# A change to a kernel

A Trainium2 kernel in Tile for eight cores. Each change is traced through the code before it is run; then its result is given, and at the end why.

## The inputs

From the reference program:

~~~python
kernel_name = 'mk_early_fusion_d1_tok_img512_r4_6033d2'
~~~

The reference program's inputs, by name, type and shape, before any split over the cores:

~~~text
x: bfloat16 [64, 3, 224, 224]
txt: bfloat16 [64, 128, 128]
L0_tok_W: bfloat16 [128, 2352]
L0_tok_b: bfloat16 [128]
L0_tok_class_token: bfloat16 [1, 128]
L0_tok_pos_embed: bfloat16 [65, 128]
L0_attn_W_qkv: bfloat16 [128, 256]
L0_attn_gn_qkv_scale: bfloat16 [256]
L0_attn_gn_qkv_bias: bfloat16 [256]
L0_attn_rel_emb: bfloat16 [32, 511]
L0_attn_gn_out_scale: bfloat16 [128]
L0_attn_gn_out_bias: bfloat16 [128]
L0_ffn_Wg: bfloat16 [128, 8]
L0_ffn_W1: bfloat16 [8, 128, 512]
L0_ffn_b1: bfloat16 [8, 512]
L0_ffn_W2: bfloat16 [8, 512, 128]
L0_ffn_b2: bfloat16 [8, 128]
~~~

## The kernel

This version passes the check below.

~~~python
import numpy as np
import ml_dtypes
from concourse import mybir, bass
AF = mybir.ActivationFunctionType
ALU = mybir.AluOpType
AX = mybir.AxisListType
F32 = mybir.dt.float32
I32 = mybir.dt.int32
BF = mybir.dt.bfloat16
L = 193
NT = 25
LI = 200
TK = 97
def input_shard_spec():
    A = ("core_a", "core_b", "hbm")
    return {"x": (A, None, None, None), "txt": (A, None, None)}
def _consts():
    p = np.arange(128)[:, None]
    n = np.arange(128)[None, :]
    ident = (p == n).astype(np.float32)
    cmat = ident - 1.0 / 128
    onesm = np.full((128, 128), 1.0 / 128, np.float32)
    maskq = (np.arange(16)[None, :] == p // 8).astype(np.float32)
    maskz = ((p % 8) == (n % 8)).astype(np.float32)
    fold = np.zeros((128, 2, 32), np.float32)
    onesp = np.zeros((128, 2, 32), np.float32)
    for hh in range(2):
        onesp[:, hh, hh * 16:hh * 16 + 16] = 1.0
        fold[np.arange(128), hh, hh * 16 + np.arange(128) // 8] = 1.0
    msub = ident.copy()
    msub[0, :] = -1.0
    msub[:, 0] = 0.0
    cb = np.concatenate([ident, cmat, onesm, maskq, maskz, fold.reshape(128, 64),
                         onesp.reshape(128, 64), msub], axis=1)
    g8 = (p // 8 == n // 8) / 8.0
    g4 = (p // 4 == n // 4) / 4.0
    h = (n % 64) // 8
    d = n % 8
    selq = (p == h * 16 + 8 + d).astype(np.float32)
    selk = (p == h * 16 + d).astype(np.float32)
    cf = np.concatenate([g8, g4, selq, selk], axis=1).astype(np.float32)
    return cb.astype(ml_dtypes.bfloat16), cf
def kernel(tc, ins, outs):
    nc = tc.nc
    out = outs[0]
    V, S, G, T = nc.vector, nc.scalar, nc.gpsimd, nc.tensor
    cb_np, cf_np = _consts()
    cb_d = nc.inline_tensor(cb_np, name="cbf16")
    hot_np = np.zeros((8, 8, 128), np.float32)
    hot_np[np.arange(8), np.arange(8), 0] = 1.0
    hot_d = nc.inline_tensor(hot_np.astype(ml_dtypes.bfloat16), name="hotrow")
    cf_d = nc.inline_tensor(cf_np, name="cf32")
    with tc.sbuf_pool(name="cst", bufs=1) as cst, \
         tc.sbuf_pool(name="wk", bufs=1) as wk, \
         tc.tile_pool(name="dr", bufs=1, space=bass.MemoryType.DRAM) as dr, \
         tc.psum_pool(name="pa", bufs=3) as pa, \
         tc.psum_pool(name="ph", bufs=2) as ph, \
         tc.psum_pool(name="po", bufs=1) as po:
        def atile(shape, dt=F32):
            return pa.tile(shape, dt, name="a", tag="a")
        def htile(shape, dt=F32):
            return ph.tile(shape, dt, name="h", tag="h")
        su_cm = tc.sbuf_pool(name="su", bufs=1)
        su = su_cm.__enter__()
        Wn = su.tile([128, 2352], BF, name="Wn")
        xt = [su.tile([84, 2, 8, 224], BF, name=f"xt{p}") for p in range(4)]
        txt = su.tile([128, 8, 128], BF, name="txt")
        cb = cst.tile([128, cb_np.shape[1]], BF, name="cb")
        cf = cst.tile([128, 512], F32, name="cf")
        wn = cst.tile([128, 8, 32], BF, name="wn")
        pos = cst.tile([65, 128], BF, name="pos")
        pr = cst.tile([16, 128], BF, name="pr")
        RX = cst.tile([128, 217], BF, name="RX")
        RV0 = cst.tile([128, 16, LI], BF, name="RV0")
        RV1 = cst.tile([65, 16, LI], BF, name="RV1")
        W1 = su.tile([128, 8, 512], BF, name="W1")
        W2 = cst.tile([128, 32, 128], BF, name="W2")
        b1 = su.tile([8, 512], BF, name="b1")
        hot = su.tile([8, 8, 128], BF, name="hot")
        wg = cst.tile([128, 8], BF, name="wg")
        rel = ins["L0_attn_rel_emb"]
        nc.sync.dma_start(out=Wn[:], in_=ins["L0_tok_W"][:, :])
        def load_x(p, eng):
            for b in range(2):
                for c in range(3):
                    eng.dma_start(out=xt[p][28 * c:28 * c + 28, b],
                                  in_=ins["x"][2 * p + b, c].rearrange("(y i) w -> i y w", i=28))
        S.dma_start(out=cb[:], in_=cb_d[:, :])
        load_x(0, nc.sync)
        S.dma_start(out=pos[:], in_=ins["L0_tok_pos_embed"][:, :])
        S.dma_start(out=txt[:, 0:2], in_=ins["txt"][0:2].rearrange("b t c -> t b c"))
        S.dma_start(out=wn[:], in_=ins["L0_attn_W_qkv"][:].rearrange("c (h t) -> c h t", h=8))
        S.dma_start(out=cf[:], in_=cf_d[:, :])
        G.dma_start(out=pr[0:1, :], in_=ins["L0_tok_class_token"][:, :])
        G.dma_start(out=pr[1:2, :], in_=ins["L0_tok_b"][:].unsqueeze(0))
        for r, nm in ((2, "L0_attn_gn_qkv_scale"), (4, "L0_attn_gn_qkv_bias")):
            v = ins[nm][:].rearrange("(o h t) -> o h t", o=1, h=8)
            dst = pr[r:r + 1, :].rearrange("o (h t) -> o h t", h=8)
            G.dma_start(out=dst[:, :, 0:8], in_=v[:, :, 8:16])
            G.dma_start(out=dst[:, :, 8:16], in_=v[:, :, 0:8])
            G.dma_start(out=pr[r + 1:r + 2, :].rearrange("o (h t) -> o h t", h=8), in_=v[:, :, 16:32])
        G.dma_start(out=pr[6:7, :], in_=ins["L0_attn_gn_out_scale"][:].unsqueeze(0))
        G.dma_start(out=pr[7:8, :], in_=ins["L0_attn_gn_out_bias"][:].unsqueeze(0))
        G.dma_start(out=pr[8:16, :], in_=ins["L0_ffn_b2"][:, :])
        for s in range(8):
            S.dma_start(out=RX[16 * s:16 * s + 16, :],
                        in_=bass.AP(tensor=rel, offset=25 * s, ap=[[511, 16], [1, 217]]))
        load_x(1, nc.sync)
        nc.sync.dma_start(out=txt[:, 2:8], in_=ins["txt"][2:8].rearrange("b t c -> t b c"))
        load_x(2, nc.sync)
        nc.sync.dma_start(out=RV0[:], in_=bass.AP(tensor=rel, offset=16 * 511, ap=[[1, 128], [511, 16], [1, LI]]))
        nc.sync.dma_start(out=RV1[:], in_=bass.AP(tensor=rel, offset=16 * 511 + 128, ap=[[1, 65], [511, 16], [1, LI]]))
        load_x(3, nc.sync)
        nc.sync.dma_start(out=W1[:], in_=ins["L0_ffn_W1"][:].rearrange("e d f -> d e f"))
        nc.sync.dma_start(out=b1[:], in_=ins["L0_ffn_b1"][:, :])
        nc.sync.dma_start(out=hot[:], in_=hot_d[:, :, :])
        nc.sync.dma_start(out=W2[:], in_=ins["L0_ffn_W2"][:].rearrange("e (k f) d -> f (e k) d", f=128))
        nc.sync.dma_start(out=wg[:], in_=ins["L0_ffn_Wg"][:, :])
        o = 0
        ident = cb[:, o:o + 128]; o += 128
        cmat = cb[:, o:o + 128]; o += 128
        onesm = cb[:, o:o + 128]; o += 128
        maskq = cb[:, o:o + 16]; o += 16
        maskz = cb[:, o:o + 128]; o += 128
        fold = cb[:, o:o + 64].rearrange("p (k m) -> p k m", k=2); o += 64
        onesp = cb[:, o:o + 64].rearrange("p (k m) -> p k m", k=2); o += 64
        msub = cb[:, o:o + 128]; o += 128
        g8, g4, selq, selk = (cf[:, 128 * k:128 * k + 128] for k in range(4))
        eps5 = cst.tile([128, 1], F32, name="eps5")
        eps4 = cst.tile([128, 1], F32, name="eps4")
        G.memset(eps5[:], 1e-5)
        G.memset(eps4[:], 1e-4)
        hT = [cst.tile([128, 2, 194], BF, name=f"hT{p}") for p in range(4)]
        LREL = [cst.tile([128, 16, LI], BF, name=f"LREL{k}") for k in range(2)]
        LQK = [cst.tile([128, 16, LI], BF, name=f"LQK{p}") for p in range(2)]
        QQ = [cst.tile([128, L], BF, name=f"QQ{p}") for p in range(4)]
        KR = [cst.tile([128, L], BF, name=f"KR{p}") for p in range(4)]
        VP0 = [cst.tile([128, 2, 8, 32], BF, name=f"VP0{p}") for p in range(4)]
        VP1 = [cst.tile([65, 2, 8, 32], BF, name=f"VP1{p}") for p in range(4)]
        for k in range(2):
            V.memset(LREL[k][:].rearrange("p a b -> p (a b)").bitcast(F32), 0.0)
        for p in range(4):
            G.memset(VP0[p][:], 0.0)
            G.memset(VP1[p][:], 0.0)
            if p < 2:
                G.memset(LQK[p][:, :, L:LI], 0.0)
            G.memset(hT[p][:, :, L:194], 0.0)
        maskqf = cst.tile([128, 16, L], BF, name="maskqf")
        G.tensor_copy(maskqf[:], maskq.unsqueeze(2).to_broadcast([128, 16, L]))
        wA = cst.tile([128, 8, 16], BF, name="wA")
        wV = cst.tile([128, 8, 16], BF, name="wV")
        wQ = cst.tile([128, 8, 8], BF, name="wQ")
        wK = cst.tile([128, 8, 8], BF, name="wK")
        G.tensor_copy(wA[:, :, 0:8], wn[:, :, 8:16])
        G.tensor_copy(wA[:, :, 8:16], wn[:, :, 0:8])
        G.tensor_copy(wV[:], wn[:, :, 16:32])
        G.tensor_copy(wQ[:], wn[:, :, 0:8])
        G.tensor_copy(wK[:], wn[:, :, 8:16])
        scr = [dr.tile([2, 128, L], BF, name=f"scr{p}") for p in range(4)]
        PT = cst.tile([128, 16], F32, name="PT")
        posT = cst.tile([128, 65], F32, name="posT")
        ps = atile([128, 1024], BF)
        T.transpose(ps[:, 0:16], pr[:], ident[0:16, 0:16])
        T.transpose(ps[:, 16:81], pos[:], ident[0:65, 0:65])
        V.tensor_copy(PT[:], ps[:, 0:16])
        V.tensor_copy(posT[:], ps[:, 16:81])
        gos, gob = PT[:, 6:7], PT[:, 7:8]
        b2c = cst.tile([128, 1], F32, name="b2c")
        V.tensor_reduce(out=b2c[:], in_=PT[:, 8:16], axis=AX.X, op=ALU.add)
        V.tensor_scalar(out=b2c[:], in0=b2c[:], scalar1=2.0, scalar2=None, op0=ALU.mult)
        WT = su.tile([84, 28, 128], BF, name="WT")
        Wv = Wn[:].rearrange("h (q j) -> h q j", j=28)
        for k in range(2):
            wp = htile([128, 2, 1024], BF)
            for j in range(14):
                T.transpose(wp[0:84, j // 7, 128 * (j % 7):128 * (j % 7) + 128], Wv[:, :, 14 * k + j], ident)
            for q in range(2):
                eng = V.tensor_copy if q == 0 else S.copy
                eng(WT[:, 14 * k + 7 * q:14 * k + 7 * q + 7, :],
                    wp[0:84, q, 0:896].rearrange("p (j h) -> p j h", j=7))
        def prep(p):
            h = hT[p]
            tp = atile([128, 1024], BF)
            for b in range(2):
                T.transpose(tp[:, 128 * b:128 * b + 128], txt[:, 2 * p + b, :], ident)
            S.copy(h[:, :, 65:L], tp[:, 0:256].rearrange("p (b t) -> p b t", b=2))
            pt = atile([128, 2, 64])
            xv = xt[p][:].rearrange("q b y (w j) -> q (b y) w j", j=28)
            for j in range(28):
                T.matmul(pt[:].rearrange("h b (y w) -> h (b y) w", w=8), lhsT=WT[:, j, :], rhs=xv[:, :, :, j],
                         start=(j == 0), stop=(j == 27))
            V.scalar_tensor_tensor(out=h[:, :, 1:65], in0=pt[:], scalar=PT[:, 1:2],
                                   in1=posT[:, 1:65].unsqueeze(1).to_broadcast([128, 2, 64]),
                                   op0=ALU.add, op1=ALU.mult)
            V.tensor_tensor(out=h[:, :, 0:1], in0=PT[:, 0:1].unsqueeze(1).to_broadcast([128, 2, 1]),
                            in1=posT[:, 0:1].unsqueeze(1).to_broadcast([128, 2, 1]), op=ALU.mult)
            yield
            hc = atile([128, 2, L])
            T.matmul(hc[:], lhsT=cmat, rhs=h[:, :, 0:L], start=True, stop=True)
            sq = su.tile([128, 2, L], BF, name="sq", tag="sq", bufs=1)
            S.activation(sq[:], hc[:], AF.Square)
            va = atile([128, 2, L])
            T.matmul(va[:], lhsT=onesm, rhs=sq[:], start=True, stop=True)
            rs = su.tile([128, 2, L], F32, name="rs", tag="rs", bufs=1)
            S.activation(rs[:], va[:], AF.Ln, bias=eps5[:])
            S.activation(rs[:], rs[:], AF.Exp, scale=-0.5)
            xl = su.tile([128, 2, L], BF, name="xl", tag="xl", bufs=2)
            V.tensor_tensor(out=xl[:], in0=hc[:], in1=rs[:], op=ALU.mult)
            yield
            av = htile([128, 2, 512])
            T.matmul(av[:, 0, 0:386].rearrange("p (b t) -> p b t", b=2), lhsT=wA[:].rearrange("c h e -> c (h e)"), rhs=xl[:], start=True, stop=True)
            T.matmul(av[:, 1, 0:386].rearrange("p (b t) -> p b t", b=2), lhsT=wV[:].rearrange("c h e -> c (h e)"), rhs=xl[:, :, ::-1], start=True, stop=True)
            qk = atile([128, 2, L])
            for b in range(2):
                T.matmul(qk[64 * b:64 * b + 64, 0], lhsT=wQ[:].rearrange("c h e -> c (h e)"), rhs=xl[:, b, :], start=True, stop=True)
            for b in range(2):
                T.matmul(qk[64 * b:64 * b + 64, 1], lhsT=wK[:].rearrange("c h e -> c (h e)"), rhs=xl[:, b, ::-1], start=True, stop=True)
            st = wk.tile([128, 4, 6], F32, name="st", tag="st", bufs=2)
            mv = wk.tile([128, 4, 3], F32, name="mv", tag="mv", bufs=2)
            for k in range(4):
                V.bn_stats(out=st[:, k], in_=av[:, k // 2, L * (k % 2):L * (k % 2) + L])
            for k in range(4):
                V.bn_aggr(out=mv[:, k, 0:2], in_=st[:, k])
            V.tensor_tensor(out=mv[:, :, 2], in0=mv[:, :, 0], in1=mv[:, :, 0], op=ALU.mult)
            gp = atile([128, 64])
            T.matmul(gp[:, 0:12], lhsT=g8, rhs=mv[:].rearrange("p a b -> p (a b)"), start=True, stop=True)
            gs = wk.tile([128, 4, 3], F32, name="gs", tag="gs", bufs=2)
            V.tensor_copy(gs[:].rearrange("p a b -> p (a b)"), gp[:, 0:12])
            vg = wk.tile([128, 4], F32, name="vg", tag="vg", bufs=2)
            m2 = wk.tile([128, 4], F32, name="m2", tag="m2", bufs=2)
            V.tensor_tensor(out=m2[:], in0=gs[:, :, 0], in1=gs[:, :, 0], op=ALU.mult)
            V.tensor_tensor(out=vg[:], in0=gs[:, :, 1], in1=gs[:, :, 2], op=ALU.add)
            V.tensor_tensor(out=vg[:], in0=vg[:], in1=m2[:], op=ALU.subtract)
            S.activation(vg[:], vg[:], AF.Ln, bias=eps4[:])
            S.activation(vg[:], vg[:], AF.Exp, scale=-0.5)
            ac = wk.tile([128, 4, 2], F32, name="ac", tag="ac", bufs=2)
            V.tensor_tensor(out=ac[:, :, 0].rearrange("p (k b) -> p k b", k=2), in0=vg[:].rearrange("p (k b) -> p k b", k=2),
                            in1=PT[:, 2:4].unsqueeze(2).to_broadcast([128, 2, 2]), op=ALU.mult)
            V.tensor_tensor(out=m2[:], in0=gs[:, :, 0], in1=ac[:, :, 0], op=ALU.mult)
            V.tensor_tensor(out=ac[:, :, 1].rearrange("p (k b) -> p k b", k=2),
                            in0=PT[:, 4:6].unsqueeze(2).to_broadcast([128, 2, 2]),
                            in1=m2[:].rearrange("p (k b) -> p k b", k=2), op=ALU.subtract)
            gq = atile([128, 64])
            T.matmul(gq[:, 0:4], lhsT=selq, rhs=ac[:, 0:2].rearrange("p a b -> p (a b)"), start=True, stop=True)
            T.matmul(gq[:, 4:8], lhsT=selk, rhs=ac[:, 0:2].rearrange("p a b -> p (a b)"), start=True, stop=True)
            aq = wk.tile([128, 2, 2], F32, name="aq", tag="aq", bufs=2)
            gqv = gq[:, 0:8].rearrange("p (q b c) -> p q b c", q=2, b=2)
            V.tensor_copy(aq[0:64], gqv[0:64, :, 0])
            V.tensor_copy(aq[64:128], gqv[64:128, :, 1])
            yield
            qn = su.tile([128, 2, L], BF, name="qn", tag="qn", bufs=2)
            for b in range(2):
                V.tensor_scalar(out=qn[:, b], in0=av[:, 0, L * b:L * b + L], scalar1=ac[:, b, 0:1], scalar2=ac[:, b, 1:2],
                                op0=ALU.mult, op1=ALU.add)
            nc.sync.dma_start(out=scr[p][:].rearrange("b c t -> c b t"), in_=qn[:])
            S.activation(QQ[p][:], qk[:, 0], AF.Identity, bias=aq[:, 0, 1:2], scale=aq[:, 0, 0:1])
            V.tensor_scalar(out=KR[p][:], in0=qk[:, 1], scalar1=aq[:, 1, 0:1], scalar2=aq[:, 1, 1:2], op0=ALU.mult, op1=ALU.add)
            vn = su.tile([128, 2, L], BF, name="vn", tag="vn", bufs=2)
            for b in range(2):
                S.activation(vn[:, b], av[:, 1, L * b:L * b + L], AF.Identity, bias=ac[:, 2 + b, 1:2], scale=ac[:, 2 + b, 0:1])
            vp = atile([128, 4, 128], BF)
            for b in range(2):
                T.transpose(vp[:, b], vn[:, b, 0:128], ident)
                T.transpose(vp[0:65, 2 + b], vn[:, b, 128:L], ident)
            for b in range(2):
                for (dst, src) in ((VP0[p], vp[:, b]), (VP1[p], vp[0:65, 2 + b])):
                    for hh in range(2):
                        V.tensor_copy(dst[:, b].rearrange("p (g k) m -> p g k m", k=2)[:, :, hh, 16 * hh:16 * hh + 16],
                                      src.rearrange("p (g k d) -> p g k d", k=2, d=16)[:, :, hh])
            yield
        def fill(p):
            for s in range(8):
                ni = min(25, L - 25 * s)
                nc.sync.dma_start(out=LREL[p % 2][16 * s:16 * s + 16, :, 25 * s:25 * s + ni],
                                  in_=scr[p][:, :, 25 * s:25 * s + ni].rearrange("b (h e) t -> e (b h) t", e=16))
            V.tensor_tensor(out=LQK[p % 2][:, :, 0:L], in0=QQ[p][:].unsqueeze(1).to_broadcast([128, 16, L]), in1=maskqf[:], op=ALU.mult)
        def attn_logits(p, LS):
            lrel = LREL[p % 2][:].rearrange("p n i -> p (n i)").rearrange("p (n a) -> p n a", a=NT)
            lqk = LQK[p % 2][:].rearrange("p n i -> p (n i)").rearrange("p (n a) -> p n a", a=NT)
            for g in range(13):
                n = min(2, NT - 2 * g)
                ps = atile([128, 2, L])
                for k in range(n):
                    a = 2 * g + k
                    T.matmul(ps[:, k], lhsT=lrel[:, :, a], rhs=RX[:, a:a + L], start=True, stop=False)
                    T.matmul(ps[:, k], lhsT=lqk[:, :, a], rhs=KR[p][:], start=False, stop=True)
                mx = wk.tile([128, 2], F32, name="mx", tag="mx", bufs=3)
                V.tensor_reduce(out=mx[:, 0:n], in_=ps[:, 0:n], axis=AX.X, op=ALU.max)
                V.tensor_tensor(out=LS[:, 2 * g:2 * g + n], in0=ps[:, 0:n],
                                in1=mx[:, 0:n].unsqueeze(2).to_broadcast([128, n, L]), op=ALU.subtract)
                yield
        def attn_exp(LS, E):
            for lo, hi in ((0, 8), (8, 16), (16, NT)):
                S.activation(E[:, lo:hi].rearrange("p a j -> p (a j)"), LS[:, lo:hi].rearrange("p a j -> p (a j)"), AF.Exp)
        rv0 = RV0[:].rearrange("p d u -> p (d u)").rearrange("p (n a) -> p n a", a=NT)
        rv1 = RV1[:].rearrange("p d u -> p (d u)").rearrange("p (n a) -> p n a", a=NT)
        def newton(v, n, np_):
            y = wk.tile([128, 8], F32, name="ny", tag="ny", bufs=2)
            t = wk.tile([128, 8], F32, name="nt", tag="nt", bufs=2)
            Y, Tm = y[0:np_, 0:n], t[0:np_, 0:n]
            V.tensor_scalar(out=Tm.bitcast(I32), in0=v.bitcast(I32), scalar1=1, scalar2=None, op0=ALU.logical_shift_right)
            V.tensor_scalar(out=Y.bitcast(I32), in0=Tm.bitcast(I32), scalar1=-1.0, scalar2=float(0x5F3759DF), op0=ALU.mult, op1=ALU.add)
            for _ in range(3):
                V.tensor_tensor(out=Tm, in0=Y, in1=Y, op=ALU.mult)
                V.scalar_tensor_tensor(out=Tm, in0=Tm, scalar=-0.5, in1=v, op0=ALU.mult, op1=ALU.mult)
                V.scalar_tensor_tensor(out=Y, in0=Tm, scalar=1.5, in1=Y, op0=ALU.add, op1=ALU.mult)
            return y
        def attn_out(p, E, h2, wt):
            ET0 = wk.tile([128, NT, 128], BF, name="ET0", tag="ET0")
            ET1 = wk.tile([65, NT, 128], BF, name="ET1", tag="ET1")
            Z = wk.tile([128, NT, 128], BF, name="Z", tag="Z")
            for q in range(7):
                n = min(4, NT - 4 * q)
                ep = atile([128, 8, 128], BF)
                for k in range(n):
                    T.transpose(ep[:, k], E[:, 4 * q + k, 0:128], ident)
                    T.transpose(ep[0:65, 4 + k], E[:, 4 * q + k, 128:L], ident)
                V.tensor_copy(ET0[:, 4 * q:4 * q + n], ep[:, 0:n])
                V.tensor_copy(ET1[:, 4 * q:4 * q + n], ep[0:65, 4:4 + n])
                yield
                wp = atile([128, 4, 128])
                for k in range(n):
                    a = 4 * q + k
                    T.matmul(wp[:, k], lhsT=rv0[:, :, a], rhs=ET0[:, a], start=True, stop=False)
                    T.matmul(wp[:, k], lhsT=rv1[:, :, a], rhs=ET1[:, a], start=False, stop=True)
                V.tensor_tensor(out=Z[:, 4 * q:4 * q + n], in0=wp[:, 0:n],
                                in1=maskz.unsqueeze(1).to_broadcast([128, n, 128]), op=ALU.mult)
                yield
            st = wk.tile([128, 2, 6], F32, name="st2", tag="st2", bufs=2)
            mv = wk.tile([128, 2, 3], F32, name="mv2", tag="mv2", bufs=2)
            O = wk.tile([128, 2, LI], F32, name="O", tag="O", bufs=1)
            for b in range(2):
                av = atile([128, 512])
                for r, c0 in ((0, 0), (1, LI)):
                    for kc in range(3 if r == 0 else 2):
                        for hh in range(2):
                            for g in range(4):
                                h = 2 * g + hh
                                bh = b * 8 + h
                                if kc == 2:
                                    lhsT, src = fold[:, hh], Z
                                elif r == 0:
                                    lhsT, src = (VP0[p][:, b, h], ET0) if kc == 0 else (VP1[p][:, b, h], ET1)
                                else:
                                    lhsT, src = (onesp[:, hh], ET0) if kc == 0 else (onesp[0:65, hh], ET1)
                                T.matmul(av[32 * g:32 * g + 32, c0:c0 + LI].rearrange("p (s a) -> p a s", a=NT),
                                         lhsT=lhsT, rhs=src[:, :, 8 * bh:8 * bh + 8],
                                         start=(r == 0 and kc == 0 and hh == 0), stop=True,
                                         skip_group_check=True, tile_position=(0, 32 * g))
                rc = wk.tile([128, LI], F32, name="rc", tag="rc", bufs=2)
                V.reciprocal(out=rc[:], in_=av[:, LI:2 * LI])
                V.tensor_tensor(out=O[:, b], in0=av[:, 0:LI], in1=rc[:], op=ALU.mult)
                V.bn_stats(out=st[:, b], in_=O[:, b, 0:L])
                V.bn_aggr(out=mv[:, b, 0:2], in_=st[:, b])
                yield
            V.tensor_tensor(out=mv[:, :, 2], in0=mv[:, :, 0], in1=mv[:, :, 0], op=ALU.mult)
            gp = atile([128, 64])
            T.matmul(gp[:, 0:6], lhsT=g4, rhs=mv[:].rearrange("p a b -> p (a b)"), start=True, stop=True)
            gs = wk.tile([128, 2, 3], F32, name="gs2", tag="gs2", bufs=2)
            V.tensor_copy(gs[:].rearrange("p a b -> p (a b)"), gp[:, 0:6])
            vg = wk.tile([128, 2], F32, name="vg2", tag="vg2", bufs=2)
            m2 = wk.tile([128, 2], F32, name="m22", tag="m22", bufs=2)
            V.tensor_tensor(out=m2[:], in0=gs[:, :, 0], in1=gs[:, :, 0], op=ALU.mult)
            V.tensor_tensor(out=vg[:], in0=gs[:, :, 1], in1=gs[:, :, 2], op=ALU.add)
            V.scalar_tensor_tensor(out=vg[:], in0=vg[:], scalar=1e-4, in1=m2[:], op0=ALU.add, op1=ALU.subtract)
            y = newton(vg[:], 2, 128)
            av_ = wk.tile([128, 2], F32, name="ga", tag="ga", bufs=2)
            cv_ = wk.tile([128, 2], F32, name="gc", tag="gc", bufs=2)
            V.tensor_scalar(out=av_[:], in0=y[:, 0:2], scalar1=gos, scalar2=None, op0=ALU.mult)
            V.tensor_tensor(out=m2[:], in0=gs[:, :, 0], in1=av_[:], op=ALU.mult)
            V.tensor_scalar(out=cv_[:], in0=m2[:], scalar1=-1.0, scalar2=gob, op0=ALU.mult, op1=ALU.add)
            yield
            tmp = wk.tile([128, 2, L], F32, name="tmp", tag="tmp", bufs=1)
            for b in range(2):
                V.tensor_scalar(out=tmp[:, b], in0=O[:, b, 0:L], scalar1=av_[:, b:b + 1], scalar2=cv_[:, b:b + 1], op0=ALU.mult, op1=ALU.add)
            V.tensor_tensor(out=h2[:, :, 0:L], in0=tmp[:], in1=hT[p][:, :, 0:L], op=ALU.add)
            V.memset(h2[:, :, L:194], 0.0)
            yield
            tp = atile([128, 4, 128], BF)
            lg = po.tile([128, 64], F32, name="lg", tag="o")
            for b in range(2):
                for k in range(2):
                    T.transpose(tp[0:TK, 2 * b + k], h2[:, b, k::2], ident)
                    T.matmul(lg[0:TK, 8 * (2 * b + k):8 * (2 * b + k) + 8], lhsT=h2[:, b, k::2], rhs=wgc[:], start=True, stop=True)
            st4 = wk.tile([128, 4, 6], F32, name="st4", tag="st4", bufs=2)
            mv4 = wk.tile([128, 4, 2], F32, name="mv4", tag="mv4", bufs=2)
            t8 = wk.tile([128, 4, 8], F32, name="t8", tag="t8", bufs=2)
            for k in range(4):
                V.bn_stats(out=st4[0:TK, k], in_=tp[0:TK, k])
            for k in range(4):
                V.bn_aggr(out=mv4[0:TK, k], in_=st4[0:TK, k])
            for k in range(4):
                V.max(out=t8[0:TK, k], in_=lg[0:TK, 8 * k:8 * k + 8])
            vv = wk.tile([128, 4], F32, name="vv", tag="vv", bufs=2)
            V.tensor_scalar(out=vv[0:TK], in0=mv4[0:TK, :, 1], scalar1=1e-5, scalar2=None, op0=ALU.add)
            y = newton(vv[0:TK], 4, TK)
            dl = wk.tile([128, 4], F32, name="dl", tag="dl", bufs=2)
            V.tensor_tensor(out=dl[0:TK], in0=t8[0:TK, :, 0], in1=t8[0:TK, :, 1], op=ALU.subtract)
            V.tensor_tensor(out=dl[0:TK], in0=dl[0:TK], in1=y[0:TK, 0:4], op=ALU.mult)
            th = wk.tile([128, 4], F32, name="th", tag="th", bufs=2)
            S.activation(th[0:TK], dl[0:TK], AF.Tanh, scale=0.5)
            rp = wk.tile([128, 2, 4], F32, name="rp", tag="rp", bufs=2)
            for i, sg in ((0, 0.5), (1, -0.5)):
                V.tensor_scalar(out=rp[0:TK, i], in0=th[0:TK], scalar1=sg, scalar2=0.5, op0=ALU.mult, op1=ALU.add)
            V.tensor_tensor(out=rp[0:TK], in0=rp[0:TK], in1=y[0:TK, 0:4].unsqueeze(1).to_broadcast([TK, 2, 4]), op=ALU.mult)
            yield
            wi = wk.tile([128, 2, 4, 128], BF, name="wi", tag="wi", bufs=1)
            V.memset(wi[0:TK, :, :, 0:1], 1.0)
            for i in range(2):
                for k in range(4):
                    V.tensor_scalar(out=wi[0:TK, i, k, 1:128], in0=tp[0:TK, k, 1:128], scalar1=mv4[0:TK, k, 0:1],
                                    scalar2=rp[0:TK, i, k:k + 1], op0=ALU.subtract, op1=ALU.mult)
            yield
            wtp = atile([128, 8, TK + 1], BF)
            for i in range(2):
                for k in range(4):
                    T.transpose(wtp[:, 4 * i + k, 0:TK], wi[0:TK, i, k], ident[0:TK, 0:TK])
            V.tensor_copy(wt[:].rearrange("p i (k t) -> p (i k) t", k=4), wtp[:, :, 0:TK])
            yield
        W1p = cst.tile([128, 8, 512], BF, name="W1p")
        wgc = cst.tile([128, 8], BF, name="wgc")
        def prep_ffn():
            ps = atile([128, 64])
            T.matmul(ps[:, 0:8], lhsT=cmat, rhs=wg[:], start=True, stop=True)
            V.tensor_copy(wgc[:], ps[:, 0:8])
            for e in range(8):
                ps = atile([128, 512])
                T.matmul(ps[:], lhsT=msub, rhs=W1[:, e], start=True, stop=False)
                T.matmul(ps[:], lhsT=hot[:, e], rhs=b1[:], start=False, stop=True)
                S.copy(W1p[:, e], ps[:])
                yield
        NC4 = 4 * TK
        def ffn(p, wt, h2, snd):
            acc = po.tile([128, NC4], F32, name="acc", tag="o")
            for ft in range(32):
                hp = htile([128, 2, 512])
                for i in range(2):
                    T.matmul(hp[:, i, 0:NC4], lhsT=W1p[:, ft // 4, 128 * (ft % 4):128 * (ft % 4) + 128], rhs=wt[:, i], start=True, stop=True)
                hb = ff.tile([128, 2, NC4], BF, name="hb", tag="hb", bufs=4)
                S.activation(hb[:], hp[:, :, 0:NC4], AF.Gelu)
                hs = ff.tile([128, NC4], BF, name="hs", tag="hs", bufs=4)
                if ft % 4 == 3:
                    for i in range(2):
                        T.matmul(acc[:], lhsT=W2[:, ft], rhs=hb[:, i], start=(ft == 0 and i == 0), stop=(ft == 31 and i == 1))
                else:
                    G.tensor_tensor(out=hs[:], in0=hb[:, 0], in1=hb[:, 1], op=ALU.add)
                    T.matmul(acc[:], lhsT=W2[:, ft], rhs=hs[:], start=(ft == 0), stop=(ft == 31))
                yield
            oT = ff.tile([128, 2, 2, TK], BF, name="oT", tag="oT", bufs=2)
            V.scalar_tensor_tensor(out=oT[:].rearrange("p b k t -> p (b k) t"), in0=acc[:].rearrange("p (k t) -> p k t", k=4), scalar=b2c[:],
                                   in1=h2p(h2),
                                   op0=ALU.add, op1=ALU.add)
            op = atile([128, 4, 128], BF)
            for k in range(4):
                T.transpose(op[0:TK, k], oT[:, k // 2, k % 2], ident)
            V.tensor_copy(snd[:], op[0:TK].rearrange("p k c -> p (k c)"))
            yield
        hperm = {}
        def h2p(h2):
            return hperm[id(h2)][:]
        def store(p, snd, rcv):
            with tc.collective(replica_groups=[list(range(8))], shared_outs=[rcv[:]], sems=1) as cc:
                (sem,) = cc.sems
                inc = cc.remote_dma_broadcast_einops(rcv[:], snd[:], remote_sem=sem, repeat="R p f -> S p R f")
                cc.wait_inc(sem, inc, acquire=[rcv[:]])
            ov = out[:].rearrange("(r q) t c -> q t r c", q=8)
            for b in range(2):
                src = rcv[:, :, 256 * b:256 * b + 256]
                dst = ov[2 * p + b]
                nc.sync.dma_start(out=dst[0:192].rearrange("(t k) r c -> t r k c", k=2).rearrange("t r k c -> t r (k c)"), in_=src[0:96])
                nc.sync.dma_start(out=dst[192:193], in_=src[96:97, :, 0:128])
        def run(*gens):
            gens = [iter(g) for g in gens]
            while gens:
                for g in list(gens):
                    try:
                        next(g)
                    except StopIteration:
                        gens.remove(g)
        def mix(main, side, ratio):
            acc = 0.0
            side_live = True
            for _ in main:
                acc += ratio
                while acc >= 1.0 and side_live:
                    acc -= 1.0
                    try:
                        next(side)
                    except StopIteration:
                        side_live = False
            for _ in side:
                pass
        h2s = [cst.tile([128, 2, 194], BF, name=f"h2_{p}") for p in range(2)]
        hps = [cst.tile([128, 4, TK], BF, name=f"hp_{p}") for p in range(2)]
        wts = [cst.tile([128, 2, NC4], BF, name=f"wt_{p}") for p in range(2)]
        for k in range(2):
            hperm[id(h2s[k])] = hps[k]
        def attn(p):
            LS = wk.tile([128, NT, L], F32, name="LS", tag="LS")
            E = wk.tile([128, NT, L], BF, name="E", tag="E")
            yield from attn_logits(p, LS)
            attn_exp(LS, E)
            yield
            yield from attn_out(p, E, h2s[p % 2], wts[p % 2])
            h2 = h2s[p % 2]
            for b in range(2):
                G.tensor_copy(hps[p % 2][:, 2 * b:2 * b + 2, :], h2[:, b].rearrange("p (t k) -> p k t", k=2))
            yield
        run(prep(0))
        fill(0)
        run(prep(1))
        fill(1)
        run(attn(0), prep_ffn())
        run(prep(2))
        run(prep(3))
        su_cm.__exit__(None, None, None)
        ff_cm = tc.sbuf_pool(name="ff", bufs=1, reuse_waits="tile")
        ff = ff_cm.__enter__()
        snds = [ff.tile([TK, 512], BF, name=f"snd{p}") for p in range(4)]
        rcvs = [ff.tile([TK, 8, 512], BF, name=f"rcv{p}") for p in range(4)]
        for p in range(4):
            f = ffn(p, wts[p % 2], h2s[p % 2], snds[p])
            if p < 2:
                fill(p + 2)
            if p < 3:
                mix(f, attn(p + 1), 1.1)
            else:
                run(f)
            store(p, snds[p], rcvs[p])
        ff_cm.__exit__(None, None, None)
~~~

## The check

Each version is built for the chip and then run in the instruction-level simulator with its race detector on. The run must end, and the outputs must be finite and agree with the reference within bounds. A version can fail by a data race, a semaphore race, a deadlock, NaN or inf, wrong values, a read of memory that it has not written, or a refusal by the build. The simulator fills memory that was never written with NaN and refuses most reads of bytes that still belong to an earlier tile. Tile gives a tile its slot at its first write; tiles of one tag take their slots in the order in which the code first writes them, while other ready work may be reordered; a deadlock over slots is found when the kernel is built.

## Change 1, to the kernel above

~~~diff
--- before.py
+++ after.py
@@ -38,7 +38,9 @@
     d = n % 8
     selq = (p == h * 16 + 8 + d).astype(np.float32)
     selk = (p == h * 16 + d).astype(np.float32)
-    cf = np.concatenate([g8, g4, selq, selk], axis=1).astype(np.float32)
+    selb = [(p // 8 == b * 8 + n // 16).astype(np.float32) for b in range(2)]
+    masks = (np.arange(8)[None, :] == p % 8).astype(np.float32)
+    cf = np.concatenate([g8, g4, selq, selk] + selb + [masks], axis=1).astype(np.float32)
     return cb.astype(ml_dtypes.bfloat16), cf
 def kernel(tc, ins, outs):
     nc = tc.nc
@@ -66,7 +68,7 @@
         xt = [su.tile([84, 2, 8, 224], BF, name=f"xt{p}") for p in range(4)]
         txt = su.tile([128, 8, 128], BF, name="txt")
         cb = cst.tile([128, cb_np.shape[1]], BF, name="cb")
-        cf = cst.tile([128, 512], F32, name="cf")
+        cf = cst.tile([128, 776], F32, name="cf")
         wn = cst.tile([128, 8, 32], BF, name="wn")
         pos = cst.tile([65, 128], BF, name="pos")
         pr = cst.tile([16, 128], BF, name="pr")
@@ -126,6 +128,13 @@
         onesp = cb[:, o:o + 64].rearrange("p (k m) -> p k m", k=2); o += 64
         msub = cb[:, o:o + 128]; o += 128
         g8, g4, selq, selk = (cf[:, 128 * k:128 * k + 128] for k in range(4))
+        selb = [cf[:, 512:640], cf[:, 640:768]]
+        masks = cf[:, 768:776]
+        nhalf = cst.tile([128, 4], F32, name="nhalf")
+        G.memset(nhalf[:], -0.5)
+        onec = cst.tile([128, 1], BF, name="onec")
+        G.memset(onec[:], 1.0)
+        S.preload_act_table_set("natural_log_exp_and_others")
         eps5 = cst.tile([128, 1], F32, name="eps5")
         eps4 = cst.tile([128, 1], F32, name="eps4")
         G.memset(eps5[:], 1e-5)
@@ -178,6 +187,8 @@
                 eng = V.tensor_copy if q == 0 else S.copy
                 eng(WT[:, 14 * k + 7 * q:14 * k + 7 * q + 7, :],
                     wp[0:84, q, 0:896].rearrange("p (j h) -> p j h", j=7))
+        def rsqrt(v, np_, n):
+            G.tensor_tensor(out=v, in0=v, in1=nhalf[0:np_, 0:n], op=ALU.pow)
         def prep(p):
             h = hT[p]
             tp = atile([128, 1024], BF)
@@ -230,9 +241,8 @@
             m2 = wk.tile([128, 4], F32, name="m2", tag="m2", bufs=2)
             V.tensor_tensor(out=m2[:], in0=gs[:, :, 0], in1=gs[:, :, 0], op=ALU.mult)
             V.tensor_tensor(out=vg[:], in0=gs[:, :, 1], in1=gs[:, :, 2], op=ALU.add)
-            V.tensor_tensor(out=vg[:], in0=vg[:], in1=m2[:], op=ALU.subtract)
-            S.activation(vg[:], vg[:], AF.Ln, bias=eps4[:])
-            S.activation(vg[:], vg[:], AF.Exp, scale=-0.5)
+            V.scalar_tensor_tensor(out=vg[:], in0=vg[:], scalar=1e-4, in1=m2[:], op0=ALU.add, op1=ALU.subtract)
+            rsqrt(vg[:], 128, 4)
             ac = wk.tile([128, 4, 2], F32, name="ac", tag="ac", bufs=2)
             V.tensor_tensor(out=ac[:, :, 0].rearrange("p (k b) -> p k b", k=2), in0=vg[:].rearrange("p (k b) -> p k b", k=2),
                             in1=PT[:, 2:4].unsqueeze(2).to_broadcast([128, 2, 2]), op=ALU.mult)
@@ -290,25 +300,14 @@
                                 in1=mx[:, 0:n].unsqueeze(2).to_broadcast([128, n, L]), op=ALU.subtract)
                 yield
         def attn_exp(LS, E):
-            for lo, hi in ((0, 8), (8, 16), (16, NT)):
-                S.activation(E[:, lo:hi].rearrange("p a j -> p (a j)"), LS[:, lo:hi].rearrange("p a j -> p (a j)"), AF.Exp)
+            S.activation(E[:].rearrange("p a j -> p (a j)"), LS[:].rearrange("p a j -> p (a j)"), AF.Exp)
         rv0 = RV0[:].rearrange("p d u -> p (d u)").rearrange("p (n a) -> p n a", a=NT)
         rv1 = RV1[:].rearrange("p d u -> p (d u)").rearrange("p (n a) -> p n a", a=NT)
-        def newton(v, n, np_):
-            y = wk.tile([128, 8], F32, name="ny", tag="ny", bufs=2)
-            t = wk.tile([128, 8], F32, name="nt", tag="nt", bufs=2)
-            Y, Tm = y[0:np_, 0:n], t[0:np_, 0:n]
-            V.tensor_scalar(out=Tm.bitcast(I32), in0=v.bitcast(I32), scalar1=1, scalar2=None, op0=ALU.logical_shift_right)
-            V.tensor_scalar(out=Y.bitcast(I32), in0=Tm.bitcast(I32), scalar1=-1.0, scalar2=float(0x5F3759DF), op0=ALU.mult, op1=ALU.add)
-            for _ in range(3):
-                V.tensor_tensor(out=Tm, in0=Y, in1=Y, op=ALU.mult)
-                V.scalar_tensor_tensor(out=Tm, in0=Tm, scalar=-0.5, in1=v, op0=ALU.mult, op1=ALU.mult)
-                V.scalar_tensor_tensor(out=Y, in0=Tm, scalar=1.5, in1=Y, op0=ALU.add, op1=ALU.mult)
-            return y
         def attn_out(p, E, h2, wt):
             ET0 = wk.tile([128, NT, 128], BF, name="ET0", tag="ET0")
             ET1 = wk.tile([65, NT, 128], BF, name="ET1", tag="ET1")
             Z = wk.tile([128, NT, 128], BF, name="Z", tag="Z")
+            RB = wk.tile([128, 2, LI], F32, name="RB", tag="RB")
             for q in range(7):
                 n = min(4, NT - 4 * q)
                 ep = atile([128, 8, 128], BF)
@@ -326,30 +325,39 @@
                 V.tensor_tensor(out=Z[:, 4 * q:4 * q + n], in0=wp[:, 0:n],
                                 in1=maskz.unsqueeze(1).to_broadcast([128, n, 128]), op=ALU.mult)
                 yield
+            sm = atile([128, 2, 256])
+            for a in range(NT):
+                T.matmul(sm[:, 0, a:a + 1], lhsT=ET0[:, a], rhs=onec[:], start=True, stop=False)
+                T.matmul(sm[:, 0, a:a + 1], lhsT=ET1[:, a], rhs=onec[0:65], start=False, stop=True)
+            rr = wk.tile([128, NT], F32, name="rr", tag="rr", bufs=2)
+            V.reciprocal(out=rr[:], in_=sm[:, 0, 0:NT])
+            rm = wk.tile([128, 8, NT], F32, name="rm", tag="rm", bufs=1)
+            G.tensor_tensor(out=rm[:], in0=rr[:].unsqueeze(1).to_broadcast([128, 8, NT]),
+                            in1=masks.unsqueeze(2).to_broadcast([128, 8, NT]), op=ALU.mult)
+            rb = atile([128, 2, 256])
+            for b in range(2):
+                T.matmul(rb[:, b, 0:LI], lhsT=selb[b], rhs=rm[:].rearrange("p s a -> p (s a)"), start=True, stop=True)
+            S.copy(RB[:], rb[:, :, 0:LI])
+            yield
             st = wk.tile([128, 2, 6], F32, name="st2", tag="st2", bufs=2)
             mv = wk.tile([128, 2, 3], F32, name="mv2", tag="mv2", bufs=2)
             O = wk.tile([128, 2, LI], F32, name="O", tag="O", bufs=1)
             for b in range(2):
-                av = atile([128, 512])
-                for r, c0 in ((0, 0), (1, LI)):
-                    for kc in range(3 if r == 0 else 2):
-                        for hh in range(2):
-                            for g in range(4):
-                                h = 2 * g + hh
-                                bh = b * 8 + h
-                                if kc == 2:
-                                    lhsT, src = fold[:, hh], Z
-                                elif r == 0:
-                                    lhsT, src = (VP0[p][:, b, h], ET0) if kc == 0 else (VP1[p][:, b, h], ET1)
-                                else:
-                                    lhsT, src = (onesp[:, hh], ET0) if kc == 0 else (onesp[0:65, hh], ET1)
-                                T.matmul(av[32 * g:32 * g + 32, c0:c0 + LI].rearrange("p (s a) -> p a s", a=NT),
-                                         lhsT=lhsT, rhs=src[:, :, 8 * bh:8 * bh + 8],
-                                         start=(r == 0 and kc == 0 and hh == 0), stop=True,
-                                         skip_group_check=True, tile_position=(0, 32 * g))
-                rc = wk.tile([128, LI], F32, name="rc", tag="rc", bufs=2)
-                V.reciprocal(out=rc[:], in_=av[:, LI:2 * LI])
-                V.tensor_tensor(out=O[:, b], in0=av[:, 0:LI], in1=rc[:], op=ALU.mult)
+                av = atile([128, 256])
+                for kc in range(3):
+                    for hh in range(2):
+                        for g in range(4):
+                            h = 2 * g + hh
+                            bh = b * 8 + h
+                            if kc == 2:
+                                lhsT, src = fold[:, hh], Z
+                            else:
+                                lhsT, src = (VP0[p][:, b, h], ET0) if kc == 0 else (VP1[p][:, b, h], ET1)
+                            T.matmul(av[32 * g:32 * g + 32, 0:LI].rearrange("p (s a) -> p a s", a=NT),
+                                     lhsT=lhsT, rhs=src[:, :, 8 * bh:8 * bh + 8],
+                                     start=(kc == 0 and hh == 0), stop=True,
+                                     skip_group_check=True, tile_position=(0, 32 * g))
+                V.tensor_tensor(out=O[:, b], in0=av[:, 0:LI], in1=RB[:, b], op=ALU.mult)
                 V.bn_stats(out=st[:, b], in_=O[:, b, 0:L])
                 V.bn_aggr(out=mv[:, b, 0:2], in_=st[:, b])
                 yield
@@ -363,10 +371,10 @@
             V.tensor_tensor(out=m2[:], in0=gs[:, :, 0], in1=gs[:, :, 0], op=ALU.mult)
             V.tensor_tensor(out=vg[:], in0=gs[:, :, 1], in1=gs[:, :, 2], op=ALU.add)
             V.scalar_tensor_tensor(out=vg[:], in0=vg[:], scalar=1e-4, in1=m2[:], op0=ALU.add, op1=ALU.subtract)
-            y = newton(vg[:], 2, 128)
+            rsqrt(vg[:], 128, 2)
             av_ = wk.tile([128, 2], F32, name="ga", tag="ga", bufs=2)
             cv_ = wk.tile([128, 2], F32, name="gc", tag="gc", bufs=2)
-            V.tensor_scalar(out=av_[:], in0=y[:, 0:2], scalar1=gos, scalar2=None, op0=ALU.mult)
+            V.tensor_scalar(out=av_[:], in0=vg[:], scalar1=gos, scalar2=None, op0=ALU.mult)
             V.tensor_tensor(out=m2[:], in0=gs[:, :, 0], in1=av_[:], op=ALU.mult)
             V.tensor_scalar(out=cv_[:], in0=m2[:], scalar1=-1.0, scalar2=gob, op0=ALU.mult, op1=ALU.add)
             yield
@@ -377,7 +385,7 @@
             V.memset(h2[:, :, L:194], 0.0)
             yield
             tp = atile([128, 4, 128], BF)
-            lg = po.tile([128, 64], F32, name="lg", tag="o")
+            lg = atile([128, 64])
             for b in range(2):
                 for k in range(2):
                     T.transpose(tp[0:TK, 2 * b + k], h2[:, b, k::2], ident)
@@ -393,24 +401,22 @@
                 V.max(out=t8[0:TK, k], in_=lg[0:TK, 8 * k:8 * k + 8])
             vv = wk.tile([128, 4], F32, name="vv", tag="vv", bufs=2)
             V.tensor_scalar(out=vv[0:TK], in0=mv4[0:TK, :, 1], scalar1=1e-5, scalar2=None, op0=ALU.add)
-            y = newton(vv[0:TK], 4, TK)
+            rsqrt(vv[0:TK], TK, 4)
             dl = wk.tile([128, 4], F32, name="dl", tag="dl", bufs=2)
             V.tensor_tensor(out=dl[0:TK], in0=t8[0:TK, :, 0], in1=t8[0:TK, :, 1], op=ALU.subtract)
-            V.tensor_tensor(out=dl[0:TK], in0=dl[0:TK], in1=y[0:TK, 0:4], op=ALU.mult)
+            V.tensor_tensor(out=dl[0:TK], in0=dl[0:TK], in1=vv[0:TK, 0:4], op=ALU.mult)
             th = wk.tile([128, 4], F32, name="th", tag="th", bufs=2)
             S.activation(th[0:TK], dl[0:TK], AF.Tanh, scale=0.5)
             rp = wk.tile([128, 2, 4], F32, name="rp", tag="rp", bufs=2)
             for i, sg in ((0, 0.5), (1, -0.5)):
                 V.tensor_scalar(out=rp[0:TK, i], in0=th[0:TK], scalar1=sg, scalar2=0.5, op0=ALU.mult, op1=ALU.add)
-            V.tensor_tensor(out=rp[0:TK], in0=rp[0:TK], in1=y[0:TK, 0:4].unsqueeze(1).to_broadcast([TK, 2, 4]), op=ALU.mult)
-            yield
+            V.tensor_tensor(out=rp[0:TK], in0=rp[0:TK], in1=vv[0:TK, 0:4].unsqueeze(1).to_broadcast([TK, 2, 4]), op=ALU.mult)
             wi = wk.tile([128, 2, 4, 128], BF, name="wi", tag="wi", bufs=1)
             V.memset(wi[0:TK, :, :, 0:1], 1.0)
             for i in range(2):
                 for k in range(4):
                     V.tensor_scalar(out=wi[0:TK, i, k, 1:128], in0=tp[0:TK, k, 1:128], scalar1=mv4[0:TK, k, 0:1],
                                     scalar2=rp[0:TK, i, k:k + 1], op0=ALU.subtract, op1=ALU.mult)
-            yield
             wtp = atile([128, 8, TK + 1], BF)
             for i in range(2):
                 for k in range(4):
@@ -432,20 +438,29 @@
         NC4 = 4 * TK
         def ffn(p, wt, h2, snd):
             acc = po.tile([128, NC4], F32, name="acc", tag="o")
+            pend = []
+            def mm2():
+                ft, srcs = pend.pop(0)
+                for k, src in enumerate(srcs):
+                    T.matmul(acc[:], lhsT=W2[:, ft], rhs=src, start=(ft == 0 and k == 0),
+                             stop=(ft == 31 and k == len(srcs) - 1))
             for ft in range(32):
                 hp = htile([128, 2, 512])
                 for i in range(2):
                     T.matmul(hp[:, i, 0:NC4], lhsT=W1p[:, ft // 4, 128 * (ft % 4):128 * (ft % 4) + 128], rhs=wt[:, i], start=True, stop=True)
-                hb = ff.tile([128, 2, NC4], BF, name="hb", tag="hb", bufs=4)
+                if len(pend) > 2:
+                    mm2()
+                hb = ff.tile([128, 2, NC4], BF, name="hb", tag="hb", bufs=5)
                 S.activation(hb[:], hp[:, :, 0:NC4], AF.Gelu)
-                hs = ff.tile([128, NC4], BF, name="hs", tag="hs", bufs=4)
                 if ft % 4 == 3:
-                    for i in range(2):
-                        T.matmul(acc[:], lhsT=W2[:, ft], rhs=hb[:, i], start=(ft == 0 and i == 0), stop=(ft == 31 and i == 1))
+                    pend.append((ft, (hb[:, 0], hb[:, 1])))
                 else:
+                    hs = ff.tile([128, NC4], BF, name="hs", tag="hs", bufs=5)
                     G.tensor_tensor(out=hs[:], in0=hb[:, 0], in1=hb[:, 1], op=ALU.add)
-                    T.matmul(acc[:], lhsT=W2[:, ft], rhs=hs[:], start=(ft == 0), stop=(ft == 31))
+                    pend.append((ft, (hs[:],)))
                 yield
+            while pend:
+                mm2()
             oT = ff.tile([128, 2, 2, TK], BF, name="oT", tag="oT", bufs=2)
             V.scalar_tensor_tensor(out=oT[:].rearrange("p b k t -> p (b k) t"), in0=acc[:].rearrange("p (k t) -> p k t", k=4), scalar=b2c[:],
                                    in1=h2p(h2),
@@ -488,8 +503,6 @@
                         next(side)
                     except StopIteration:
                         side_live = False
-            for _ in side:
-                pass
         h2s = [cst.tile([128, 2, 194], BF, name=f"h2_{p}") for p in range(2)]
         hps = [cst.tile([128, 4, TK], BF, name=f"hp_{p}") for p in range(2)]
         wts = [cst.tile([128, 2, NC4], BF, name=f"wt_{p}") for p in range(2)]
@@ -505,12 +518,15 @@
             h2 = h2s[p % 2]
             for b in range(2):
                 G.tensor_copy(hps[p % 2][:, 2 * b:2 * b + 2, :], h2[:, b].rearrange("p (t k) -> p k t", k=2))
+            if p < 2:
+                fill(p + 2)
             yield
         run(prep(0))
         fill(0)
         run(prep(1))
         fill(1)
-        run(attn(0), prep_ffn())
+        run(attn(0))
+        run(prep_ffn())
         run(prep(2))
         run(prep(3))
         su_cm.__exit__(None, None, None)
@@ -518,13 +534,11 @@
         ff = ff_cm.__enter__()
         snds = [ff.tile([TK, 512], BF, name=f"snd{p}") for p in range(4)]
         rcvs = [ff.tile([TK, 8, 512], BF, name=f"rcv{p}") for p in range(4)]
+        def chain():
+            for p in range(1, 4):
+                yield from attn(p)
+        side = chain()
         for p in range(4):
-            f = ffn(p, wts[p % 2], h2s[p % 2], snds[p])
-            if p < 2:
-                fill(p + 2)
-            if p < 3:
-                mix(f, attn(p + 1), 1.1)
-            else:
-                run(f)
+            mix(ffn(p, wts[p % 2], h2s[p % 2], snds[p]), side, 1.15)
             store(p, snds[p], rcvs[p])
         ff_cm.__exit__(None, None, None)
~~~

### Trace

1. The hunks, in order.
   - `_consts`: adds `selb` (two 128x128) and `masks` (128x8) to `cf`.
   - `cf` tile: width 512 to 776.
   - Setup: slices `selb`, `masks`; new tiles `nhalf`, `onec` with GpSimd memsets; an activation table preload.
   - `rsqrt` on GpSimd with `ALU.pow`, replacing Ln/Exp in `prep` and `newton` in `attn_out`.
   - `attn_exp`: one activation instead of three.
   - `attn_out`: new `RB`, `sm`, `rr`, `rm`, `rb`; softmax sums move from `onesp` matmuls to `onec` matmuls; `av` shrinks to 256 columns.
   - `lg` moves from tag `o` to tag `a`; two yields go.
   - `ffn`: second matmuls are deferred through `pend`; `hb`, `hs` get 5 buffers.
   - `mix` no longer drains `side`.
   - `attn`: `fill(p + 2)` for p < 2 at its end.
   - Driver: `run(attn(0))`, then `run(prep_ffn())`; one `chain()` over attn 1..3; ratio 1.15; the fills leave the final loop.

2. Constants. The width is 4*128 + 2*128 + 8 = 776, matching the tile and the DMA of `cf_d[:, :]`. `selb` is at 512:640 and 640:768, `masks` at 768:776, all written by that one load. `nhalf` and `onec` are memset before any use. This closes.

3. `rsqrt`: is the operand legal? `v` is SBUF in each use (`vg`, `vv`), and `nhalf` is SBUF fp32, so GpSimd touches no PSUM. Eps is added first: `scalar=1e-4` in both group norms, and `vv` gets 1e-5. The value is overwritten in place and `vg`/`vv` is read afterwards in place of `y`. The three uses of `y` became `vg[:]` once and `vv[0:TK, 0:4]` twice. Names are consistent.

4. Softmax sums: is `sm[:, 0, a]` the right denominator? `ET0[:, a]` is [128 j, 128 m], `onec` is [128, 1], so the result is the sum over j for row m and window a; `ET1` adds the remaining 65. Each column's group has start then stop before the next column's start. The Trainium skill's PSUM page says the first matmul of a group clears bits over the whole bank but leaves data, so finished columns survive a later start. Columns 0..24 are all written before `reciprocal` reads `0:NT`.

5. Broadcast back: `rm[m, s, a] = rr[m, a] * (m % 8 == s)`. `selb[b][m, n]` is 1 when m // 8 == b*8 + n // 16. With row m = bh*8 + s, output row n gets head n // 16 of batch b, so `rb[n, b, s*25+a]` is the reciprocal for token 25s + a. That agrees with the `(s a)` layout of `av`. `rb` is 2x256 fp32 = 2 KiB, one bank. `S.copy` reads 0:200 of each half, exactly what was written.

6. `av` at 256 columns: `start=(kc == 0 and hh == 0)` fires once for each of the four 32-partition quadrants, whose zero regions are separate. hh = 1 and kc = 1, 2 accumulate over the same 200 columns. Nothing else is written in that bank. Closes.

7. Tag `a`: `tp`, `lg`, then `wtp` are three tiles with `bufs=3`. `wtp`'s first write needs `wi`, which needs `tp` and `vv`, and neither needs a fourth slot. An `atile` from `ffn` (`op`) is written after its last yield; it waits for a release that depends on already emitted work. PSUM banks stay 3 + 2*2 + 1 = 8. No cycle shows.

8. `ffn` pending: at ft = 0, 1, 2 nothing pops; at ft = 3 `len(pend)` is 3 and ft = 0 pops with `start=True`. At ft = 31 the list has three entries, one pops, one is appended, and the loop after drains the rest, the last with ft = 31 and k = 1 giving `stop=True`. Live `hb`: those of ft-2, ft-1, ft and one more before its pop, at most 4 against 5 buffers. Closes.

9. `mix` without draining: does `attn(p+1)` finish before `ffn(p+1)`? Yields of one attn: 13 logits, 1 exp, 14 in the q loop, 1 sums, 2 per batch, 1, 1, 1 at the end of `attn_out`, 1 in `attn`: 35. `ffn` yields 33 times, and 33*1.15 = 37.95, so 37 side steps after `ffn(0)`, 75 after `ffn(1)`, over 105 after `ffn(2)`. 37 ≥ 35, 75 ≥ 70 and 113 ≥ 105. Each `wts` slot is written in time, and `attn(2)` writes `wts[0]` after step 70 - 2, during `ffn(1)`, when `ffn(0)` has been emitted. Closes.

10. The moved fill. `attn` now ends with `if p < 2:` / `fill(p + 2)`. Who has written `scr[2]` and `QQ[2]` when this is emitted for p = 0? The driver lines are `run(prep(0))`, `fill(0)`, `run(prep(1))`, `fill(1)`, `run(attn(0))`, `run(prep_ffn())`, `run(prep(2))`. `run(attn(0))` exhausts the generator, so `fill(2)` is emitted inside it, before `prep(2)` starts.
   - `fill(2)` emits eight DMAs `in_=scr[p][:, :, 25 * s:25 * s + ni]` with p = 2. For s = 0 that is columns 0:25, for s = 7 columns 175:193. The only writer of `scr[2]` is `nc.sync.dma_start(out=scr[p][:]...` in `prep(2)`, later in program order.
   - Its multiply reads `QQ[p][:]` with p = 2. The only writer is `S.activation(QQ[p][:], ...)` in `prep(2)`, also later. No memset covers `QQ` or `scr`.

11. Can dependency tracking rescue this by delaying the read until `prep(2)`? Tile tracks accesses in traced order: a read before a write gives a write-after-read edge, so `prep(2)`'s writes come after `fill(2)`'s reads, not before. Neither tile has a first write by then. The old code called `fill(p + 2)` in the last loop, after `run(prep(2))` and `run(prep(3))`; that ordering went with the removed lines.

12. Does a second fill mend pair 2? No other `fill(2)` remains; `chain()` runs `attn(1)`, whose end gives `fill(3)`. There `prep(3)` has run, so `scr[3]` and `QQ[3]` are written and `LREL[1]` has been consumed by `attn(1)`. Only p = 0 is broken. The contents would go into `LREL[0]` and `LQK[0]`, read by `attn(2)`'s logits.

13. Weighing. Steps 2 to 9 close. Step 10 is fixed by program order and occurs on every schedule: DRAM and SBUF tiles are read before any write. The first thing met should be a refused read of unwritten memory; NaN reaching the logits is the alternative if that read were let through.

Verdict before the run: it reads memory that it has not written, or goes out of bounds (chance of passing: 3 in 100).

### Result

The version produced NaN or inf.

~~~text
concourse.bass_interp.WorkerFailure: Worker process crashed during simulation: 1 (exit code 1), 2 (exit code 1), 3 (exit code 1), 4 (exit code 1), 5 (exit code 1), 6 (exit code 1), 7 (exit code 1), 8 (exit code 1)
Worker 1 raised bass_rust.NonfiniteError: scr2_252 has 4608 nan elements, 100%
(The other workers' errors are in this exception's `raised`, and on stderr.)
~~~

## Trying a fix

Step 10 found it: `scr2_252` is `scr[2]`, and 4608 = 2*128*18 is its s = 7 slice. `fill(2)` must follow `prep(2)`. The same slip, unreported: `attn(0)` reads `wgc` before `prep_ffn()`, now run afterwards, writes it; that call must come first.

~~~diff
--- before.py
+++ after.py
@@ -519,5 +519,5 @@
             for b in range(2):
                 G.tensor_copy(hps[p % 2][:, 2 * b:2 * b + 2, :], h2[:, b].rearrange("p (t k) -> p k t", k=2))
-            if p < 2:
+            if p == 1:
                 fill(p + 2)
             yield
@@ -526,7 +526,8 @@
         run(prep(1))
         fill(1)
+        run(prep_ffn())
         run(attn(0))
-        run(prep_ffn())
         run(prep(2))
+        fill(2)
         run(prep(3))
         su_cm.__exit__(None, None, None)
~~~

`fill(2)` now reads `scr[2]` and `QQ[2]` after their writers and refills `LREL[0]` after `attn(0)`; `fill(3)` stays in `attn(1)`, after `prep(3)`. `wgc` is written before its first use. No tile is added, and `prep_ffn` holds tag `a` tiles only briefly. The 35 side steps per `attn` still fit 37 per `ffn`. What remains is an untested part the NaN hid, such as GpSimd `pow` or the reciprocal broadcast. Chance of passing: 84 in 100.

The patched version passed the check.

The pass confirms that the two moves suffice together; neither was run alone, and the patched version was not run on a chip. It does not show that the early `wgc` read alone would fail. The patch cures the fault. It gives up `fill(2)` inside `attn` and puts all of `prep_ffn()` ahead of `attn(0)`; moving only the three lines that make `wgc` would also order that read.

## Why change 1 failed

The emission order is read from the code. Tile orders accesses as traced, so a read emitted before the only write of its tile gets no wait on that write. In the kernel before the change, `fill(p + 2)` stood in the last loop, after `run(prep(2))` and `run(prep(3))`.

The same rule covers `rhs=wgc[:]`: `run(attn(0), prep_ffn())` wrote `wgc` on `prep_ffn`'s first step, long before `attn_out` read it, and the sequential calls lost that.

A chip is harmed too: no other `fill(2)` exists, so `attn(2)` would take its logits from stale bytes, and `attn(0)` would take its gate from them (neither was run).

The trace in hindsight. The cause was right, though the trace ranked another symptom first. Step 10 decided it.

Step 13 is false in "The first thing met should be a refused read of unwritten memory": the run reported NaN in the source of that read. The step's alternative, NaN reaching the logits, is not what was reported either. Step 9 is false in "75 after `ffn(1)`" and "113 ≥ 105": `acc = 0.0` restarts in each `mix`, so 37 steps each give 74 and 111, still enough for 70 and 105. Its "2 per batch" is one yield per batch, two in all; the sum of 35 stands. Step 7 is false in "is written after its last yield": `op` is written before the last yield of `ffn`, the 33rd. Its conclusion stands, since no tile of tag `a` in `attn` is live across a yield.

The trace missed the early read of `wgc`; the patched version does not have it. The failing run bears out step 11: dependency tracking did not delay the read of `scr[2]`.

To carry over. When a call moves into a generator or an interleaved run becomes sequential, list in emission order the first writer of each buffer it reads, including those (here `scr[2]`, `QQ[2]` and `wgc`) whose writer sits in another generator.
